# A change to a kernel

A Trainium2 kernel in raw Bass. Each change is traced through the code before it is run; then its result is given, and at the end why.

## The inputs

From the reference program:

~~~python
kernel_name = 'mk_gnn_resnorm_d4_gnn_r8_17ee26'
~~~

The reference program's inputs, by name, type and shape:

~~~text
x: float32 [6250, 64]
src: int32 [200000]
dst: int32 [200000]
edge_attr_32: float32 [200000, 32]
edge_attr_4: float32 [200000, 4]
edge_type_33: int32 [200000]
edge_type_64: int32 [200000]
L0_gnn_w1: float32 [32, 32]
L0_gnn_b1: float32 [32]
L0_gnn_w2: float32 [32, 1024]
L0_gnn_b2: float32 [1024]
L1_gnn_weight: float32 [8, 64, 64]
L1_gnn_w_comp: float32 [64, 8]
L1_gnn_loop_weight: float32 [64, 64]
L1_gnn_bias: float32 [64]
L2_gnn_weight: float32 [64, 64]
L2_gnn_bias: float32 [64]
L3_gnn_relation_emb: float32 [32, 64]
~~~

## The kernel

This version passes the check below. Parts that the changes do not touch are left out, as marked.

~~~python
from contextlib import ExitStack
import concourse.bass as bass
from concourse import mybir
ALU = mybir.AluOpType
ACT = mybir.ActivationFunctionType
F32 = mybir.dt.float32
I32 = mybir.dt.int32
U32 = mybir.dt.uint32
BF16 = mybir.dt.bfloat16
AX = mybir.AxisListType.X
P = 128
N, D, E = 6250, 64, 200000
# ... lines 13 to 15 left out
EP = 125
ET = E // EP
GS = 2 * P
BG = 8
BT = 2 * BG
NG = -(-(E + NC * (GS - 1)) // GS)
NB = -(-NG // BG)
NB += NB % 2
NG = NB * BG
NT = NG * 2
SLOTS = NG * GS
MUL, HID, SH, NBAS, NREL1 = 16, 32, 4, 8, 64
NREL3 = 32
HP = 3 * HID
RA = HP + 16
R_SH, R_SRC, R_LANE, R_COEF = HP, HP + 4, HP + 5, HP + 8
RB = 4
# ... lines 33 to 43 left out
class Chain:
    def __init__(self, eng, sem):
        self.eng, self.sem, self.n = eng, sem, 0
    def step(self, ins):
        self.n += 1
        ins.then_inc(self.sem, 1)
    def sync(self):
        self.eng.wait_ge(self.sem, self.n)
    def do(self, ins):
        self.step(ins)
        self.sync()
    def restart(self):
        self.eng.sem_clear(self.sem)
        self.n = 0
def hold(eng, turn, sem, val):
    eng.wait_ge(sem, val)
    eng.sem_inc(turn, 1)
def alloc(nc, ctx):
    def sb(name, shape, dt=F32):
        return ctx.enter_context(nc.sbuf_tensor(name, shape, dt))
# ... lines 64 to 68 left out
def rank_phase(nc, g, x, src, dst, rec_a, rec_b):
    with ExitStack() as ctx:
        sb, ps, sem = alloc(nc, ctx)
# ... lines 72 to 96 left out
        chain_s = sem("rank_chain")
# ... lines 98 to 118 left out
        def _(sp):
# ... lines 120 to 130 left out
            with sp.Fori(0, m_a) as m:
                sp.dma_start(ra[:, bass.ds(m, 1), :], fill[:, :]).then_inc(filled, 16)
            with sp.Fori(0, m_b) as m:
                sp.dma_start(rb[:, bass.ds(m, 1), :], fill_b[:, :]).then_inc(filled, 16)
# ... lines 135 to 206 left out
def stage_phase(nc, g, type33, stage_b):
    with ExitStack() as ctx:
        sb, _, sem = alloc(nc, ctx)
# ... lines 210 to 213 left out
        loaded, chain_s, packed, stored = (sem("st_" + n) for n in ("loaded", "chain", "packed", "stored"))
# ... lines 215 to 232 left out
def scatter_phase(nc, g, ea_t, ea4, type64, w1, b1, w_comp, rec_a):
    with ExitStack() as ctx:
        sb, ps, sem = alloc(nc, ctx)
        C = 16
# ... lines 237 to 240 left out
        M_ALL = HID + NBAS
# ... lines 242 to 246 left out
        rec = [sb(f"rec{q}", [EP, C, RA]) for q in range(2)]
# ... lines 248 to 261 left out
        chain_s = sem("s_chain")
# ... lines 263 to 268 left out
        turn = sem("s_turn")
        block = ctx.enter_context(nc.Block())
        @block.sync
        def _(sp):
# ... lines 273 to 276 left out
            with sp.Fori(0, NBLK // 2) as it:
                for q in range(2):
                    b = it * 2 + q
                    sp.wait_ge(edges_done, b + 1)
                    sp.dma_start(kinds[q][NREL1:K_ONE, :], ea_t[:, bass.ds(b * W, W)]).then_inc(in_loaded[q], 16)
                    sp.dma_start(t64[q][:, :], type64[:, bass.ds(b * W, W)].broadcast_to([NREL1, W])).then_inc(in_loaded[q], 16)
                    sp.wait_ge(sent[q], it * (16 * C) + 16)
                    sp.dma_start(rec[q][:, :, R_SH:R_SH + SH], ea4[:, bass.ds(b * C, C), :]).then_inc(sh_loaded[q], 16)
        @block.gpsimd
        def _(pool):
            for q in range(2):
                pool.dma_start(scrap[:, q, :], b1).then_inc(sent[q], 16)
            with pool.Fori(0, NBLK // 2) as it:
                for q in range(2):
# ... lines 291 to 294 left out
                    for j in range(C):
                        pool.indirect_dma_start(rec_a[:, :], bass.IndirectOffsetOnAxis(ap=slot[q][:, j:j + 1], axis=0),
                                                rec[q][:, j, :], None).then_inc(sent[q], 16)
# ... lines 298 to 300 left out
        def _(pe):
# ... lines 302 to 307 left out
            with pe.Fori(0, NBLK // 2) as it:
                for q in range(2):
# ... lines 310 to 313 left out
                    for j in range(C):
                        ins = pe.matmul(p_all[q][0:EP, j // 8, (j % 8) * M_ALL:(j % 8 + 1) * M_ALL], kinds[q][:, j * EP:(j + 1) * EP],
                                        w_all[:, :], start=True, stop=True)
                    ins.then_inc(edges_done, 1)
                    hold(pe, turn, hots, b + 1)
                    for k in range(2):
                        for j in range(C):
                            ins = pe.matmul(p_deg[k][:, 0:NC], ohl[:, k, j, :], ohh[:, k, j, :], start=False,
                                            stop=False, skip_group_check=True)
                    ins.then_inc(deg_done, 1)
        @block.scalar
        def _(act):
            act.sem_inc(acted, 4 * SEED)
            with act.Fori(0, NBLK // 2) as it:
                for q in range(2):
# ... lines 329 to 336 left out
                    for h in range(2):
                        act.activation(b4[:, h, :, 0:3 * HID].rearrange("p c (k m) -> p c k m", k=3),
                                       p4[:, h, :, 0:HID].unsqueeze(2).broadcast_to([EP, 8, 3, HID]), ACT.Silu).then_inc(acted, 1)
                    act.activation(r4[:, :, :, R_COEF:RA], p4[:, :, :, HID:M_ALL], ACT.Copy).then_inc(acted, 1)
# ... lines 341 to 400 left out
def bc(ap, shape):
    return ap.broadcast_to(shape)
# ... lines 403 to 407 left out
def norm_phase(nc, g, upd, scale, table, tag, bias=None, relu=False):
    with ExitStack() as ctx:
        sb, ps, sem = alloc(nc, ctx)
# ... lines 411 to 414 left out
        chain_s, var_done, root_done, x_done = both
# ... lines 416 to 418 left out
        def _(dve):
# ... lines 420 to 423 left out
            if bias is not None:
                ch.do(dve.tensor_tensor(upd[:, :, :], upd[:, :, :], bc(bias[:, :].unsqueeze(1), full), ALU.add))
# ... lines 426 to 428 left out
            ch.do(dve.tensor_reduce(stat[:, 0, :], y[:, :, :], AX, ALU.add))
            ch.do(dve.tensor_scalar(stat[:, 0, :], stat[:, 0, :], 1.0 / D, None, ALU.mult))
            ch.do(dve.tensor_tensor(y[:, :, :], y[:, :, :], bc(stat[:, 0, :].unsqueeze(2), full), ALU.subtract))
            ch.do(dve.tensor_tensor(upd[:, :, :], y[:, :, :], y[:, :, :], ALU.mult))
            ch.do(dve.tensor_reduce(stat[:, 1, :], upd[:, :, :], AX, ALU.add))
            ch.do(dve.tensor_scalar(stat[:, 2, :], stat[:, 1, :], 1.0 / D, LN_EPS, ALU.mult, ALU.add))
# ... lines 435 to 437 left out
            ch.do(dve.tensor_tensor(g["x"][:, :, :], y[:, :, :], bc(stat[:, 1, :].unsqueeze(2), full), ALU.mult))
# ... lines 439 to 449 left out
def times_phase(nc, g, src, weight, width, dst, tag, w=None):
    with ExitStack() as ctx:
        sb, ps, sem = alloc(nc, ctx)
        K = 7
        stage = sb("stage" + tag, [P, K, D])
        turned = sb("turned" + tag, [D, 8, P])
# ... lines 456 to 459 left out
        both = shared(g, ("staged", "turn_done", "copied", "out_done", "kept", "t_turn"))
        staged, turn_done, copied, out_done, kept, turn = both
# ... lines 462 to 471 left out
        def _(dve):
            dve.sem_inc(kept, 1)
            with dve.Fori(0, NC // K) as i:
                hold(dve, turn, kept, i + 1)
                dve.tensor_copy(stage[:, :, :], src[:, bass.ds(i * K, K), 0:D]).then_inc(staged, 1)
                hold(dve, turn, out_done, i + 1)
                dve.tensor_copy(dst[:, bass.ds(i * K, K), 0:width],
                                p_out[:, 0:K * width].rearrange("p (k d) -> p k d", d=width)).then_inc(kept, 1)
        @block.tensor
        def _(pe):
            pe.wait_ge(loaded, 16)
            with pe.Fori(0, NC // K) as i:
                hold(pe, turn, staged, i + 1)
                for k in range(K):
                    ins = pe.transpose(p_turn[:, k, :], stage[:, k, :], g["ident"][:, :])
                ins.then_inc(turn_done, 1)
                hold(pe, turn, copied, i + 1)
                for k in range(K):
                    ins = pe.matmul(p_out[:, k * width:(k + 1) * width], turned[:, k, :], w[:, :], start=True, stop=True)
                ins.then_inc(out_done, 1)
        @block.scalar
        def _(act):
            with act.Fori(0, NC // K) as i:
                hold(act, turn, turn_done, i + 1)
                act.activation(turned[:, 0:K, :], p_turn[:, 0:K, :], ACT.Copy).then_inc(copied, 1)
def all_blocks(eng, blocks, body):
    with eng.Fori(0, blocks // 2 - 1) as it:
        for q in range(2):
            body(it * 2 + q, q, it, 2)
    for q in range(2):
        body(blocks - 2 + q, q, blocks // 2 - 1, 1 - q)
def chunks(eng, gmap, word):
    v = eng.value_load(gmap[0:1, bass.ds(word, 1)], min_val=0, max_val=2 ** (CBITS * PACK) - 1)
    regs = [eng.to_reg((v >> (CBITS * f)) & (2 ** CBITS - 1)) for f in range(PACK)]
    return [eng.bass.s_assert_within(eng.snap(r), 0, NC - 1,
                                     skip_runtime_bounds_check_because="the map's entries are made with a minimum with NC - 1")
            for r in regs]
def add_groups(dve, ch, chunk, acc, part):
    for k, c in enumerate(chunk):
        at = acc[:, bass.ds(c, 1), :]
        ch.do(dve.tensor_tensor(at, at, part(k), ALU.add))
def product_phase(nc, g, x, w2, b2, rec_a, stage_b, rec_b, acc):
    with ExitStack() as ctx:
        sb, ps, sem = alloc(nc, ctx)
        COLS = 4 * MUL * MUL
        KH = HID + 1
        SB = ET // BT
        w2s, w_rest = sb("w2s", [KH, COLS]), sb("w_rest", [KH, COLS])
        w_part = [sb(f"w_part{k}", [KH, COLS], BF16) for k in range(3)]
        w_stack = [sb(f"w_stack{k}", [3 * KH, COLS], BF16) for k in range(2)]
        K3 = 3 * HID
        ident_b = sb("l0_ident_b", [P, P], BF16)
        rec = [sb(f"l0_rec{q}", [P, BT, RA]) for q in range(2)]
        idx = [sb(f"l0_idx{q}", [P, BT], U32) for q in range(2)]
        rcb = [sb(f"l0_rcb{q}", [EP, BT, RB]) for q in range(2)]
        hot = [sb(f"l0_hot{q}", [P, BT, P]) for q in range(2)]
        xg = [sb(f"l0_xg{q}", [P, BT, D]) for q in range(2)]
        feat = [sb(f"feat{q}", [P, BT, 6, MUL]) for q in range(2)]
# ... lines 530 to 535 stand in the diff
        p_rad = [ps(f"p_rad{q}", [P, COLS]) for q in range(3)]
        p_sum = ps("l0_sum", [P, BG, D])
# ... lines 538 to 546 stand in the diff
        def _(sp):
            sp.dma_start(w2s[0:HID, :], w2).then_inc(loaded, 16)
            sp.dma_start(w2s[HID:HID + 1, :], b2).then_inc(loaded, 16)
            sp.wait_ge(w_split, 1)
            for k, parts in enumerate(((0, 1, 2), (0, 1, 0))):
                for i, part in enumerate(parts):
                    sp.dma_start(w_stack[k][i * HID:(i + 1) * HID, :], w_part[part][0:HID, :]).then_inc(w_stacked, 16)
                    sp.dma_start(w_stack[k][K3 + i:K3 + i + 1, :], w_part[part][HID:KH, :]).then_inc(w_stacked, 16)
            def load(it, q):
                b = it * 2 + q
                sp.wait_ge(rec_used, b + 1)
                sp.dma_start(rec[q][:, :, :].rearrange("p (n k) r -> p n (k r)", k=2),
                             ra[:, bass.ds(b * BG, BG), :]).then_inc(rec_in[q], 16)
            for q in range(2):
                sp.dma_start(rcb[q][:, :, :], stage_b[:, q * BT:(q + 1) * BT, :]).then_inc(rcb_in[q], 16)
            with sp.Fori(0, SB // 2 - 1) as it:
                for q in range(2):
                    load(it, q)
                    sp.wait_ge(rcb_sent[q], it * (16 * BT) + 16 * BT)
                    sp.dma_start(rcb[q][:, :, :], stage_b[:, bass.ds((it * 2 + (q + 2)) * BT, BT), :]).then_inc(rcb_in[q], 16)
            with sp.Fori(SB // 2 - 1, NB // 2) as it:
                for q in range(2):
                    load(it, q)
# ... lines 570 to 576 stand in the diff
                ch.step(pool.tensor_copy(g["src_a"][:, bass.ds(b * BT, BT)], rec[q][:, :, R_SRC]))
                ch.step(pool.tensor_copy(g["lane_a"][:, bass.ds(b * BT, BT)], rec[q][:, :, R_LANE]))
                ch.sync()
                for j in range(BT):
                    pool.indirect_dma_start(xg[q][:, j, :], None, x[:, :],
# ... lines 582 to 622 stand in the diff
            pe.wait_ge(w_stacked, 12 * 16)
            pe.sem_inc(added, 1)
            pe.sem_inc(rad_done, 5)
            Q = BT // 4
            def turn_quad(b, q, k):
                hold(pe, turn, kept, b * Q + (k + SEED))
                for j in range(4):
                    part = rec[q][:, 4 * k + j, 0:HP].bitcast(BF16)
                    pe.transpose(p_turn[:, j, 0, :],
                                 part[:, 0:3 * HID], ident_b[:, :])
                    ins = pe.transpose(p_turn[:, j, 1, :], part[:, 3 * HID:6 * HID], ident_b[:, :])
                ins.then_inc(turned, 1)
            def tile(b, j):
                hold(pe, turn, tile_done, b * BT + (3 if j == 0 else j if j < 3 else j + 1))
                for i in range(2):
                    for h in range(2):
                        ins = pe.matmul(p_rad[j % 3][:, h * 512:(h + 1) * 512], hid_t[j // 4 % 2][0:K3 + 3 * (1 - i), j % 4, i, :],
                                        w_stack[i][0:K3 + 3 * (1 - i), h * 512:(h + 1) * 512], start=(i == 0), stop=(i == 1))
                ins.then_inc(rad_done, 1)
            def first_tiles(b, q, trip):
                hold(pe, turn, rec_in[q], trip * 16 + 16)
                turn_quad(b, q, 0)
                hold(pe, turn, kept, b * Q + (1 + SEED))
                tile(b, 0)
                turn_quad(b, q, 1)
                tile(b, 1)
                tile(b, 2)
            def body(b, q, it, left):
                for j in range(3, BT):
                    if j % 4 == 0:
                        hold(pe, turn, kept, b * Q + (j // 4 + 1 + SEED))
                    tile(b, j)
                    if j % 4 == 0 and j + 4 < BT:
                        turn_quad(b, q, j // 4 + 1)
                if left:
                    first_tiles(b + 1, 1 - q, it + q)
                hold(pe, turn, msg_done, b + 1)
                hold(pe, turn, added, b + 1)
                for j in range(BT):
                    ins = pe.matmul(p_sum[:, j // 2, :], hot[q][:, j, :], msg[:, j, :], start=(j % 2 == 0), stop=(j % 2 == 1))
                ins.then_inc(sum_done, 1)
            first_tiles(0, 0, 0)
            all_blocks(pe, NB, body)
        @block.vector
        def _(dve):
            ch = Chain(dve, chain_s)
            alpha = (2.0 * MUL) ** -0.5
            ch.step(dve.tensor_copy(ident_b[:, :], g["ident"][:, :]))
            for q in range(2):
                ch.step(dve.memset(hid_t[q][K3:K3 + 3, :, :, :], 1.0))
            ch.step(dve.memset(acc[:, :, :], 0.0))
            dve.wait_ge(loaded, 32)
            ch.step(dve.tensor_scalar(w2s[:, 0:MUL * MUL], w2s[:, 0:MUL * MUL], alpha, None, ALU.mult))
            ch.step(dve.tensor_scalar(w2s[:, MUL * MUL:COLS], w2s[:, MUL * MUL:COLS], alpha * 3.0 ** -0.5, None, ALU.mult))
            ch.sync()
            ch.do(dve.tensor_copy(w_part[0][:, :], w2s[:, :]))
            ch.do(dve.tensor_tensor(w_rest[:, :], w2s[:, :], w_part[0][:, :], ALU.subtract))
            ch.do(dve.tensor_copy(w_part[1][:, :], w_rest[:, :]))
            ch.do(dve.tensor_tensor(w_part[2][:, :], w_rest[:, :], w_part[1][:, :], ALU.subtract))
            dve.sem_inc(w_split, 1)
            ch.restart()
            dve.sem_inc(w_done, 1)
            lane3 = bc(g["row"][:, :].unsqueeze(1), [P, BT, P])
            dve.sem_inc(tile_done, 3)
            dve.sem_inc(rec_used, SEED)
            def hots(q, trip):
                dve.wait_ge(rec_in[q], trip * 16 + 16)
                ch.step(dve.tensor_tensor(hot[q][:, :, :], lane3, bc(rec[q][:, :, R_LANE:R_LANE + 1], [P, BT, P]), ALU.is_equal))
# ... lines 691 to 697 stand in the diff
                                          bc(w[:, 3].unsqueeze(2), [P, MUL, 3, MUL]),
                                          bc(f[:, j, 3:6, :].unsqueeze(1), [P, MUL, 3, MUL]), ALU.mult))
            def reduce(j, behind):
                dve.wait_ge(chain_s, ch.n - behind)
                ch.step(dve.tensor_reduce(red[:, j, :], prod[j % 3][:, :, :], AX, ALU.add))
# ... lines 703 to 708 stand in the diff
                dve.sem_inc(tile_done, 1)
                reduce(0, 2)
                dve.wait_ge(chain_s, ch.n - 1)
# ... lines 712 to 728 stand in the diff
                m1 = msg[:, :, MUL:D].rearrange("p t (w i) -> p t w i", i=3)
                ch.step(dve.tensor_tensor(msg[:, :, 0:MUL], red[:, :, 0:MUL], red[:, :, MUL:2 * MUL], ALU.add))
                ch.do(dve.tensor_tensor(m1, bc(red[:, :, 32:48].unsqueeze(3), [P, BT, MUL, 3]),
                                        bc(sh1.unsqueeze(2), [P, BT, MUL, 3]), ALU.mult))
                dve.sem_inc(rec_used, 1)
                ch.do(dve.tensor_tensor(msg[:, :, MUL:D], msg[:, :, MUL:D], red[:, :, 48:96], ALU.add))
                dve.sem_inc(msg_done, 1)
                if left:
                    hots(1 - q, it + q)
                def add(k):
                    if k == 0:
                        dve.wait_ge(sum_done, b + 1)
                    at = acc[:, bass.ds(chunk[k], 1), :]
                    ch.step(dve.tensor_tensor(at, at, p_sum[:, k:k + 1, :], ALU.add))
                if left:
                    first_tiles(b + 1, 1 - q, add)
                else:
                    for k in range(BG):
                        add(k)
                        ch.sync()
                ch.sync()
                dve.sem_inc(added, 1)
                ch.restart()
            hots(0, 0)
            first_tiles(0, 0)
            ch.sync()
            ch.restart()
            all_blocks(dve, NB, body)
            ch.do(dve.tensor_scalar(g["inv_out"][:, :], g["deg"][1][:, :], 1.0, None, ALU.max))
            ch.do(dve.reciprocal(g["inv_out"][:, :], g["inv_out"][:, :]))
def quad_blocks(eng, blocks, body):
    with eng.Fori(0, blocks // 4 - 1) as it:
        for u in range(4):
            body(it * 4 + u, u, it, 2)
    for u in range(4):
        body(blocks - 4 + u, u, blocks // 4 - 1, 1 if u < 3 else 0)
def relation_phase(nc, g, table, rec_a, z):
    with ExitStack() as ctx:
        sb, ps, sem = alloc(nc, ctx)
        idx = [sb(f"l1_idx{u}", [P, BT], U32) for u in range(4)]
        coef = [sb(f"coef{u}", [P, BT, NBAS]) for u in range(4)]
        hot = [sb(f"l1_hot{q}", [P, BT, P]) for q in range(2)]
        xg = [sb(f"l1_xg{u}", [P, BT, D]) for u in range(4)]
# ... lines 772 to 776 left out
        gathered = [sem(f"l1_gathered{u}") for u in range(4)]
        both = shared(g, ["h_" + n for n in ("row_ready", "coef_ready", "coef_used", "idx_ready", "hot_done", "outer_done", "sum_done",
                                             "turn", "chain", "added")])
        row_ready, coef_ready, coef_used, idx_ready, hot_done, outer_done, sum_done, turn, chain_s, added = both
# ... lines 781 to 784 left out
        def _(sp):
            sp.sem_inc(coef_ready, 4)
            with sp.Fori(0, NB // 4) as it:
                for u in range(4):
                    b = it * 4 + u
                    sp.wait_ge(coef_ready, b + 1)
                    for k in range(2):
                        sp.dma_start(coef[u][:, :, :].rearrange("p (n k) r -> p n k r", k=2)[:, :, k, :],
                                     ra[:, bass.ds(b * BG, BG), k, R_COEF:RA]).then_inc(coef_in[u], 16)
        @block.scalar
        def _(act):
            act.activation(p_row[:, 0:P], g["row"][:, :], ACT.Copy).then_inc(row_ready, 1)
            with act.Fori(0, NB // 4) as it:
                for u in range(4):
# ... lines 799 to 801 left out
                    act.activation(p_coef[u % 2][:, 0:BT * NBAS].rearrange("p (t n) -> p t n", n=NBAS), coef[u][:, :, :], ACT.Copy).then_inc(coef_ready, 1)
        @block.gpsimd
        def _(pool):
            with pool.Fori(0, NB // 4) as it:
                for u in range(4):
                    hold(pool, turn, idx_ready, it * 4 + (u + 1))
                    for j in range(BT):
                        pool.indirect_dma_start(xg[u][:, j, :], None, table[:, :],
                                                bass.IndirectOffsetOnAxis(ap=idx[u][:, j:j + 1], axis=0)).then_inc(gathered[u], 16)
                        if j % 8 == 7:
                            hold(pool, turn, gathered[u], it * (16 * BT) + 16 * (j + 1))
        @block.tensor
        def _(pe):
            pe.sem_inc(sum_done, SEED)
            with pe.Fori(0, NB // 2) as it:
                for q in range(2):
                    b = it * 2 + q
                    hold(pe, turn, hot_done, b + 1)
                    for k in range(BG):
                        hold(pe, turn, outer_done, b * BG + (k + 1))
                        hold(pe, turn, added, b * BG + (k + 1))
                        for j in range(2):
                            ins = pe.matmul(p_sum[k % 4][:, :], hot[q][:, 2 * k + j, :],
                                            outer[k % 3][:, j, :, :].rearrange("p b d -> p (b d)"), start=(j == 0), stop=(j == 1))
                        ins.then_inc(sum_done, 1)
        @block.vector
        def _(dve):
            ch = Chain(dve, chain_s)
# ... lines 830 to 834 left out
            dve.sem_inc(added, 4)
# ... lines 836 to 841 left out
            def body(b, u, it, left):
                chunk = []
                def add(k):
                    dve.wait_ge(sum_done, b * BG + (k + 1 + SEED))
                    at = z[:, bass.ds(chunk[k], 1), :]
                    ch.step(dve.tensor_tensor(at, at, p_sum[k % 4][:, :].unsqueeze(1), ALU.add))
                dve.wait_ge(gathered[u], it * (16 * BT) + 16 * BT)
                dve.wait_ge(coef_ready, b + 5)
                pc = p_coef[u % 2][:, 0:BT * NBAS].rearrange("p (t n) -> p t n", n=NBAS)
                for k in range(BG):
                    two = slice(2 * k, 2 * k + 2)
                    ch.step(dve.tensor_tensor(outer[k % 3][:, :, :, :], bc(pc[:, two, :].unsqueeze(3), [P, 2, NBAS, D]),
                                              bc(xg[u][:, two, :].unsqueeze(2), [P, 2, NBAS, D]), ALU.mult))
                    if k % PACK == 0:
                        chunk.extend(chunks(dve, g["map"][0], b * (BG // PACK) + k // PACK))
                    if k >= 2:
                        dve.wait_ge(chain_s, ch.n - 1)
                        add(k - 2)
                        dve.wait_ge(chain_s, ch.n - 1)
                    else:
                        ch.sync()
                    dve.sem_inc(outer_done, 1)
                    if k >= 3:
                        dve.sem_inc(added, 1)
                ch.sync()
                dve.sem_inc(coef_used, 1)
                if left == 2:
                    dve.tensor_copy(idx[u][:, :], g["src_a"][:, bass.ds((b + 4) * BT, BT)]).then_inc(idx_ready, 1)
                if left:
                    hots((u + 1) % 2, b + 1)
                for k in (BG - 2, BG - 1):
                    ch.sync()
                    add(k)
                ch.sync()
                dve.sem_inc(added, 3)
                ch.restart()
# ... lines 878 to 880 left out
def basis_phase(nc, g, z, wt, acc):
    with ExitStack() as ctx:
        sb, ps, sem = alloc(nc, ctx)
        K = NBAS * D // P
        w = sb("basis_w", [P, K, D])
        stage = sb("b_stage", [P, K, P])
        turned = sb("b_turned", [P, K, P])
        p_turn = ps("b_turn", [P, K, P])
        p_out = ps("b_out", [P, D])
        loaded, staged, turn_done, copied, out_done, kept, turn = (sem("b_" + n) for n in (
# ... lines 891 to 897 left out
        def _(dve):
            dve.sem_inc(kept, 1)
            with dve.Fori(0, NC) as i:
                hold(dve, turn, kept, i + 1)
                dve.tensor_copy(stage[:, :, :].rearrange("p k d -> p (k d)").unsqueeze(1), z[:, bass.ds(i, 1), :]).then_inc(staged, 1)
                hold(dve, turn, out_done, i + 1)
                at = acc[:, bass.ds(i, 1), :]
                dve.tensor_tensor(at, at, p_out[:, :].unsqueeze(1), ALU.add).then_inc(kept, 1)
        @block.tensor
        def _(pe):
            pe.wait_ge(loaded, 16)
            with pe.Fori(0, NC) as i:
                hold(pe, turn, staged, i + 1)
                for k in range(K):
                    ins = pe.transpose(p_turn[:, k, :], stage[:, k, :], g["ident"][:, :])
                ins.then_inc(turn_done, 1)
                hold(pe, turn, copied, i + 1)
                for k in range(K):
                    ins = pe.matmul(p_out[:, :], turned[:, k, :], w[:, k, :], start=(k == 0), stop=(k == K - 1))
                ins.then_inc(out_done, 1)
        @block.scalar
        def _(act):
            with act.Fori(0, NC) as i:
                hold(act, turn, turn_done, i + 1)
                act.activation(turned[:, :, :], p_turn[:, :, :], ACT.Copy).then_inc(copied, 1)
# ... lines 923 to 931 left out
def spread_phase(nc, g, table, acc):
    with ExitStack() as ctx:
        sb, ps, sem = alloc(nc, ctx)
        idx = [sb(f"l2_idx{u}", [P, BT], U32) for u in range(4)]
        hot = [sb(f"l2_hot{q}", [P, BT, P]) for q in range(2)]
        xg = [sb(f"l2_xg{u}", [P, BT, D]) for u in range(4)]
        p_sum = [ps(f"l2_sum{q}", [P, BG, D]) for q in range(2)]
        p_row = ps("l2_row", [P, 512])
        gathered = [sem(f"l2_gathered{u}") for u in range(4)]
        both = shared(g, ["h_" + n for n in ("row_ready", "idx_ready", "hot_done", "sum_done", "added", "turn", "chain")])
        row_ready, idx_ready, hot_done, sum_done, added, turn, chain_s = both
# ... lines 943 to 945 left out
        def _(act):
            act.activation(p_row[:, 0:P], g["row"][:, :], ACT.Copy).then_inc(row_ready, 1)
            for u in range(4):
                act.activation(idx[u][:, :], g["src_a"][:, u * BT:(u + 1) * BT], ACT.Copy).then_inc(idx_ready, 1)
            with act.Fori(0, NB // 4 - 1) as it:
                for u in range(4):
                    b = it * 4 + u
                    hold(act, turn, sum_done, b + 1)
                    act.activation(idx[u][:, :], g["src_a"][:, bass.ds((b + 4) * BT, BT)], ACT.Copy).then_inc(idx_ready, 1)
        @block.gpsimd
        def _(pool):
            with pool.Fori(0, NB // 4) as it:
                for u in range(4):
                    hold(pool, turn, idx_ready, it * 4 + (u + 1))
                    for j in range(BT):
                        pool.indirect_dma_start(xg[u][:, j, :], None, table[:, :],
                                                bass.IndirectOffsetOnAxis(ap=idx[u][:, j:j + 1], axis=0)).then_inc(gathered[u], 16)
                    hold(pool, turn, gathered[u], it * (16 * BT) + 16 * BT)
        @block.tensor
        def _(pe):
            with pe.Fori(0, NB // 4) as it:
                for u in range(4):
# ... lines 968 to 971 left out
                    for j in range(BT):
                        ins = pe.matmul(p_sum[u % 2][:, j // 2, :], hot[u % 2][:, j, :], xg[u][:, j, :], start=(j % 2 == 0),
                                        stop=(j % 2 == 1))
                    ins.then_inc(sum_done, 1)
        @block.vector
        def _(dve):
# ... lines 978 to 980 left out
            dve.sem_inc(added, SEED)
# ... lines 982 to 987 left out
            def body(b, u, it, left):
                if left:
                    hots((u + 1) % 2, b + 1)
                chunk = [c for w in range(BG // PACK) for c in chunks(dve, g["map"][0], b * (BG // PACK) + w)]
                dve.wait_ge(sum_done, b + 1)
                add_groups(dve, ch, chunk, acc, lambda k: p_sum[u % 2][:, k:k + 1, :])
                ch.restart()
                dve.sem_inc(added, 1)
# ... lines 996 to 998 left out
def scale_phase(nc, g, h, table):
    with ExitStack() as ctx:
# ... lines 1001 to 1003 left out
        chain_s, rooted, degreed, h_done = both
# ... lines 1005 to 1024 left out
def in_norm_phase(nc, g):
    with ExitStack() as ctx:
        _, _, sem = alloc(nc, ctx)
        chain_s = sem("in_chain")
# ... lines 1029 to 1043 left out
def load_src_order(nc, g, rec_b, rel_emb, rel_tab, rel_t):
    with ExitStack() as ctx:
        sb, ps, sem = alloc(nc, ctx)
        rec = sb("b_rec", [P, NG, 2, RB])
        sq = sb("rel_sq", [NREL3, D])
        p_rel = ps("p_rel", [D, NREL3])
        rec_in, rel_in = sem("ld_rec_in"), sem("ld_rel_in")
        both = shared(g, ("n_chain", "var_done", "root_done", "x_done"))
        chain_s, squared, rooted, turned = both
# ... lines 1053 to 1055 left out
        def _(sp):
            sp.dma_start(rel_tab[:, 0:D], rel_emb).then_inc(rel_in, 16)
            sp.dma_start(rec[:, :, :, :].rearrange("p n k r -> p n (k r)"),
                         rec_b.rearrange("(n p k) r -> p n (k r)", p=P, k=2)).then_inc(rec_in, 16)
        @block.tensor
        def _(pe):
            pe.wait_ge(rel_in, 16)
            pe.transpose(p_rel[:, :], rel_tab[:, 0:D], g["ident"][0:NREL3, 0:NREL3]).then_inc(turned, 1)
# ... lines 1064 to 1068 left out
        def _(dve):
# ... lines 1070 to 1075 left out
            dve.wait_ge(turned, 1)
            ch.step(dve.tensor_copy(rel_t[:, :], p_rel[:, :]))
            dve.wait_ge(rec_in, 16)
# ... lines 1079 to 1084 left out
def point_phase(nc, g, tab, parts, table, tag):
    with ExitStack() as ctx:
        sb, ps, sem = alloc(nc, ctx)
# ... lines 1088 to 1092 left out
        chain_s, squared, rooted, warped, done = both
# ... lines 1094 to 1125 left out
        def _(act):
# ... lines 1127 to 1130 left out
            act.activation(t[:, 5, :], t[:, 2, :], ACT.Exp, scale=-2.0).then_inc(warped, 1)
# ... lines 1132 to 1136 left out
def rows_phase(nc, g, rel_tab, rel_parts, lane_rel, rows_l, rows_r, list_i, list_e):
    with ExitStack() as ctx:
        sb, ps, sem = alloc(nc, ctx)
# ... lines 1140 to 1147 left out
        turned, chain_s, staged, split = both
# ... lines 1149 to 1151 left out
        def _(pe):
            for k, name in enumerate(("lane_b", "rel_b")):
                for c in range(n):
                    ins = pe.transpose(p_rows[k][:, c, :], g[name][:, c * P:(c + 1) * P], g["ident_b"][:, :])
                ins.then_inc(turned, 1)
        @block.vector
        def _(dve):
# ... lines 1159 to 1170 left out
            for k in range(2):
                dve.wait_ge(turned, k + 1)
# ... lines 1173 to 1187 left out
def hop_phase(nc, g, parts, rel_parts, lane_rel, rows_l, rows_r, list_i, list_e, table, acc, tag):
    with ExitStack() as ctx:
        sb, ps, sem = alloc(nc, ctx)
# ... lines 1191 to 1210 left out
        gathered = [sem(f"h_gathered{q}" + tag) for q in range(2)]
# ... lines 1212 to 1220 left out
        def _(sp):
            def lists(b, q):
                sp.dma_start(idx[q][:, :], list_i[:, bass.ds(b, 1), :].rearrange("p o w -> p (o w)")).then_inc(idx_in[q], 16)
            def edge_ends(b, q):
                sp.dma_start(ends[q][:, :, :].rearrange("p k w -> p (k w)"),
                             list_e[:, bass.ds(b, 1), :, :].rearrange("p o k w -> p (o k w)")).then_inc(ends_in[q], 16)
# ... lines 1227 to 1234 left out
            def body(b, q, it, left):
                if left == 2:
                    hold(sp, turn, tails_read, b + 2)
                    lists(b + 2, q)
                if left:
                    rows(b + 1, 3)
                if left == 2:
                    rows(b + 2, 1)
                    hold(sp, turn, ends_used, b + 2)
                    edge_ends(b + 2, q)
                    rows(b + 2, 2)
                    rows(b + 2, 0)
# ... lines 1247 to 1255 left out
        def _(pool):
            with pool.Fori(0, NW // 2) as it:
                for q in range(2):
                    b = it * 2 + q
                    hold(pool, turn, idx_in[q], it * 16 + 16)
                    for j in range(W):
                        if j % BT == 0:
                            hold(pool, turn, tails_used, b * HU + (j // BT + 1))
                        pool.indirect_dma_start(tg[q][:, j, :], None, table[:, :],
                                                bass.IndirectOffsetOnAxis(ap=idx[q][:, j:j + 1], axis=0)).then_inc(gathered[q], 16)
# ... lines 1266 to 1268 left out
        def _(pe):
            def words(b, u):
                return chunks(pe, g["map"][1], b * (N2 // PACK) + u)
            def pick(b, k, chunk):
# ... lines 1273 to 1281 left out
                for j in range(4):
                    ins = pe.matmul(p_rel[k % 2][:, j, 0:D + 2], rhot_t[u % 3][:, 4 * i + j, :], rel_parts[:, :], start=True, stop=True)
                ins.then_inc(picked, 1)
            def body(b, q, it, left):
                chunk = {}
                for u in range(HU):
                    if left:
                        for w in (u, u + HU):
                            chunk[w] = words(b + 1, w)
                    hold(pe, turn, added, b * HU + (u + 1))
                    hold(pe, turn, relu_done, b * HU + (u + 1))
                    for j in range(u * BT, u * BT + BT):
                        if j % HP8 == 0:
                            hold(pe, turn, edge_hot, b * (2 * HU) + (j // HP8 + 1))
                        ins = pe.matmul(p_sum[u % 2][:, j % BT // 2, :], hot[j // HP8 % 3][:, j % HP8, :], hg[:, j, 0:D],
                                        start=(j % 2 == 0), stop=(j % 2 == 1))
                        if j % HP8 == HP8 - 1:
                            ins.then_inc(sum_done, 1)
                    if left:
                        for k in range(2 * u, 2 * u + 2 if u < HU - 1 else Q):
                            pick(b + 1, k, chunk)
# ... lines 1303 to 1310 left out
        def _(act):
            def quads(b, which):
                for k in which:
                    hold(act, turn, picked, b * Q + (k + 1 + AHEAD))
                    act.activation(rg[:, 4 * k:4 * k + 4, :], p_rel[k % 2][:, :, 0:D + 2], ACT.Copy).then_inc(rel_taken, 1)
                    act.activation(hg[:, 4 * k:4 * k + 4, :], p_head[k % 3][:, :, 0:T_PICK], ACT.Copy).then_inc(taken, 1)
            def relations(u):
                for j in range(u * BT, u * BT + BT):
                    ins = act.activation(rg[:, j, 0:D], rg[:, j, 0:D], ACT.Copy, scale=sc[:, 19, j:j + 1])
                ins.then_inc(scaled, 1)
            def body(b, q, it, left):
                hold(act, turn, asked, b * (5 + HU) + 1)
                act.activation(sc[:, T:T + 2, :], sc[:, NORM:NORM + 2, :], ACT.Tanh).then_inc(told, 1)
                hold(act, turn, asked, b * (5 + HU) + 2)
                act.activation(sc[:, ROOTS:ROOTS + 2, :], sc[:, ROOTS_IN:ROOTS_IN + 2, :], ACT.Sqrt).then_inc(told, 1)
                hold(act, turn, asked, b * (5 + HU) + 3)
                act.activation(sc[:, SUB, :], sc[:, SUB_IN, :], ACT.Sqrt).then_inc(told, 1)
                hold(act, turn, asked, b * (5 + HU) + 4)
                act.activation(sc[:, LOG, :], sc[:, LOG_IN, :], ACT.Ln).then_inc(told, 1)
                hold(act, turn, asked, b * (5 + HU) + 5)
                relations(0)
                relations(1)
                for u in range(HU):
                    z = slice(u * BT, u * BT + BT)
                    hold(act, turn, asked, b * (5 + HU) + (6 + u))
                    act.activation(hg[:, z, 0:D], hg[:, z, 0:D], ACT.Relu).then_inc(relu_done, 1)
                    if u == 0:
                        relations(2)
                    elif left:
                        quads(b + 1, range(2 * u - 2, 2 * u))
                    if u == 1:
                        relations(3)
                if left:
                    quads(b + 1, range(2 * HU - 2, Q))
            act.activation(p_row[:, 0:P], g["row"][:, :], ACT.Copy).then_inc(row_ready, 1)
# ... lines 1346 to 1350 left out
        def _(dve):
# ... lines 1352 to 1357 left out
            dve.sem_inc(added, 2)
# ... lines 1359 to 1372 left out
            def hots(q, b, m):
                z = slice(m * HP8, m * HP8 + HP8)
                if m >= 3:
                    dve.wait_ge(sum_done, b * (2 * HU) + (m - 2))
# ... lines 1377 to 1384 left out
            def tails(q, it):
                dve.wait_ge(gathered[q], it * (16 * W) + 16 * W)
# ... lines 1387 to 1403 left out
            def body(b, q, it, left):
                h, t, r = hg, tg[q], rg
                def op(f):
                    for half in range(2):
# ... lines 1408 to 1416 left out
                        if ch.n > 1:
                            dve.wait_ge(chain_s, ch.n - 1)
# ... lines 1419 to 1538 left out
                def add_unit(u):
                    dve.wait_ge(sum_done, b * (2 * HU) + (2 * u + 2))
                    add_groups(dve, ch, chunk[u * BG:u * BG + BG], acc, lambda k: p_sum[u % 2][:, k:k + 1, :])
                    dve.sem_inc(added, 1)
                for u in range(HU):
# ... lines 1544 to 1552 left out
                    dve.wait_ge(scaled, b * HU + (u + 1))
# ... lines 1554 to 1575 left out
def unit_phase(nc, g, acc, ent, ent_from, ent_to, tab, tag):
    with ExitStack() as ctx:
        sb, ps, sem = alloc(nc, ctx)
        sq = sb("u_sq" + tag, [P, NC, D])
        t = sb("u_t" + tag, [P, 3, NC])
        kept = sem("u_kept" + tag)
        both = shared(g, ("u_chain", "u_squared", "u_rooted", "u_done"))
        chain_s, squared, rooted, done = both
# ... lines 1584 to 1586 left out
        def _(dve):
# ... lines 1588 to 1597 left out
            dve.wait_ge(kept, 16)
# ... lines 1599 to 1602 left out
        def _(sp):
            sp.dma_start(ent[:, :, :], ent_from.rearrange("(c p) d -> p c d", p=P)).then_inc(kept, 16)
            if ent_to is not None:
                sp.wait_ge(done, 1)
                store_nodes(sp, ent_to, ent, D, kept)
                sp.wait_ge(kept, 48)
# ... lines 1609 to 1631 left out
def run(nc, x, src, dst, ea_t, ea4, type33, type64, w1, b1, w2, b2, wt, w_comp, loop_w, bias1, w_l2, bias2, rel_emb, out):
    def dram(name, shape):
        return nc.dram_tensor(name, shape, F32, kind="Internal").ap()
    rec_a, rec_b = dram("rec_a", (SLOTS, RA)), dram("rec_b", (SLOTS, RB))
# ... lines 1636 to 1643 left out
        sb, _, _ = alloc(nc, top)
        g = {"nc": nc, "top": top, "sems": {}, "row": sb("row", [P, P]), "lane": sb("lane", [P, 1]),
             "ident": sb("ident", [P, P]), "inv_out": sb("inv_out", [P, NC]), "map": [None, sb("map1", [1, NG // PACK], I32)]}
        acc = sb("acc_nodes", [P, NC, D])
# ... lines 1648 to 1753 left out
~~~

## The check

Each version is built for the chip and then run in the instruction-level simulator with its race detector on. The run must end, and the outputs must be finite and agree with the reference within bounds. A version can fail by a data race, a semaphore race, a deadlock, NaN or inf, wrong values, a read of memory that it has not written, or a refusal by the build. The simulator fills memory that was never written with NaN and refuses most reads of bytes that still belong to an earlier tile.

## Change 1, to the kernel above

~~~diff
--- before.py
+++ after.py
@@ -530,6 +530,9 @@
         vec = sb("vec", [P, BT, 3 * MUL])
         hid_t = [sb(f"hid_t{q}", [3 * KH, 4, 2, P], BF16) for q in range(2)]
         prod = [sb(f"prod{k}", [P, 96, MUL]) for k in range(3)]
+        HALF = MUL // 2
+        DEALT = 4
+        dealt = sb("prod_dealt", [P, DEALT, 96, MUL])
         red = sb("red", [P, BT, 96])
         msg = sb("msg", [P, BT, D])
         p_turn = ps("l0_turn", [K3, 4, 2, P], BF16)
@@ -538,9 +541,11 @@
         loaded, rec_in = sem("l0_loaded"), [sem(f"rec_in{q}") for q in range(2)]
         gathered = [sem(f"l0_gathered{q}") for q in range(2)]
         rcb_in, rcb_sent = [sem(f"rcb_in{q}") for q in range(2)], [sem(f"rcb_sent{q}") for q in range(2)]
-        turned, kept, rad_done, tile_done, msg_done, sum_done, rec_used, w_done, turn, chain_s, pc, feat_done, w_split, w_stacked, added = (
+        (turned, kept, rad_done, tile_done, msg_done, sum_done, rec_used, w_done, turn, chain_s, pc, feat_done, w_split, w_stacked, added,
+         scaled, dealt_done, halved) = (
             sem("l0_" + n) for n in ("turned", "kept", "rad_done", "tile_done", "msg_done", "sum_done",
-                                     "rec_used", "w_done", "turn", "chain", "pool_chain", "feat_done", "w_split", "w_stacked", "added"))
+                                     "rec_used", "w_done", "turn", "chain", "pool_chain", "feat_done", "w_split", "w_stacked", "added",
+                                     "scaled", "dealt_done", "halved"))
         block = ctx.enter_context(nc.Block())
         ra = rec_a.rearrange("(n p k) r -> p n (k r)", p=P, k=2)
         @block.sync
@@ -570,7 +575,7 @@
         @block.gpsimd
         def _(pool):
             ch = Chain(pool, pc)
-            def one(it, q, scattering):
+            def features(it, q):
                 b = it * 2 + q
                 hold(pool, turn, rec_in[q], it * 16 + 16)
                 ch.step(pool.tensor_copy(idx[q][:, :], rec[q][:, :, R_SRC]))
@@ -582,41 +587,69 @@
                                             bass.IndirectOffsetOnAxis(ap=idx[q][:, j:j + 1], axis=0)).then_inc(gathered[q], 16)
                 hold(pool, turn, gathered[q], it * (16 * BT) + 16 * BT)
                 f, r = feat[q], rec[q]
-                x0 = xg[q][:, :, 0:MUL]
                 x1 = xg[q][:, :, MUL:D].rearrange("p t (u i) -> p t u i", i=3)
-                sh0, sh1 = r[:, :, R_SH:R_SH + 1], r[:, :, R_SH + 1:R_SH + SH]
+                sh1 = r[:, :, R_SH + 1:R_SH + SH]
                 v4 = vec[:, :, :].rearrange("p t (u i) -> p t u i", i=3)
-                ch.step(pool.tensor_tensor(v4, x1, bc(sh1.unsqueeze(2), [P, BT, MUL, 3]), ALU.mult))
-                ch.step(pool.tensor_tensor(f[:, :, 0, :], x0, bc(sh0, [P, BT, MUL]), ALU.mult))
-                ch.step(pool.tensor_copy(f[:, :, 2, :], x0))
-                for i in range(3):
-                    ch.step(pool.tensor_tensor(f[:, :, 3 + i, :], x1[:, :, :, i], bc(sh0, [P, BT, MUL]), ALU.mult))
-                ch.sync()
+                ch.do(pool.tensor_tensor(v4, x1, bc(sh1.unsqueeze(2), [P, BT, MUL, 3]), ALU.mult))
                 ch.do(pool.tensor_tensor(f[:, :, 1, :], v4[:, :, :, 0], v4[:, :, :, 1], ALU.add))
                 ch.do(pool.tensor_tensor(f[:, :, 1, :], f[:, :, 1, :], v4[:, :, :, 2], ALU.add))
                 pool.sem_inc(feat_done, 1)
                 ch.restart()
-                if scattering:
-                    hold(pool, turn, rcb_in[q], it * 16 + 16)
-                    for j in range(BT):
-                        pool.indirect_dma_start(rec_b[:, :], bass.IndirectOffsetOnAxis(ap=rcb[q][:, j, 3:4].bitcast(U32), axis=0),
-                                                rcb[q][:, j, :], None).then_inc(rcb_sent[q], 16)
-            with pool.Fori(0, SB // 2) as it:
-                for q in range(2):
-                    one(it, q, True)
+            def halves(b):
+                hold(pool, turn, dealt_done, b + 1)
+                for k in range(DEALT):
+                    o = dealt[:, k, :, :]
+                    ch.step(pool.tensor_tensor(o[:, :, 0:HALF], o[:, :, 0:HALF], o[:, :, HALF:MUL], ALU.add))
+                ch.sync()
+                pool.sem_inc(halved, 1)
+                ch.restart()
+            def scatters(it, q):
+                hold(pool, turn, rcb_in[q], it * 16 + 16)
+                for j in range(BT):
+                    pool.indirect_dma_start(rec_b[:, :], bass.IndirectOffsetOnAxis(ap=rcb[q][:, j, 3:4].bitcast(U32), axis=0),
+                                            rcb[q][:, j, :], None).then_inc(rcb_sent[q], 16)
+            features(0, 0)
+            scatters(0, 0)
+            with pool.Fori(0, SB // 2 - 1) as it:
+                features(it, 1)
+                halves(it * 2)
+                scatters(it, 1)
+                features(it + 1, 0)
+                halves(it * 2 + 1)
+                scatters(it + 1, 0)
+            features(SB // 2 - 1, 1)
+            halves(SB - 2)
+            scatters(SB // 2 - 1, 1)
             with pool.Fori(SB // 2, NB // 2) as it:
                 for q in range(2):
-                    one(it, q, False)
+                    features(it, q)
+                    halves(it * 2 + (q - 1))
+            halves(NB - 1)
             for q in range(2):
                 pool.wait_ge(rcb_sent[q], 16 * BT * (SB // 2))
         @block.scalar
         def _(act):
             act.sem_inc(kept, SEED)
-            with act.Fori(0, NB) as b:
+            def scaled_features(it, q):
+                hold(act, turn, rec_in[q], it * 16 + 16)
+                hold(act, turn, gathered[q], it * (16 * BT) + 16 * BT)
+                f, r = feat[q], rec[q]
+                x1 = xg[q][:, :, MUL:D].rearrange("p t (u i) -> p t i u", i=3)
+                act.activation(f[:, :, 2, :], xg[q][:, :, 0:MUL], ACT.Copy)
+                for j in range(BT):
+                    sh0 = r[:, j, R_SH:R_SH + 1]
+                    act.activation(f[:, j, 0, :], xg[q][:, j, 0:MUL], ACT.Copy, scale=sh0)
+                    ins = act.activation(f[:, j, 3:6, :], x1[:, j, :, :], ACT.Copy, scale=sh0)
+                ins.then_inc(scaled, 1)
+            def body(b, q, it, left):
                 for k in range(BT // 4):
                     hold(act, turn, turned, b * (BT // 4) + k + 1)
                     hold(act, turn, rad_done, b * BT + 4 * k + 1)
                     act.activation(hid_t[k % 2][0:K3, :, :, :], p_turn[:, :, :, :], ACT.Copy).then_inc(kept, 1)
+                if left:
+                    scaled_features(it + q, 1 - q)
+            scaled_features(0, 0)
+            all_blocks(act, NB, body)
         @block.tensor
         def _(pe):
             pe.wait_ge(w_done, 1)
@@ -691,7 +724,7 @@
             def products(b, q, j):
                 dve.wait_ge(rad_done, b * BT + (j + 1 + 5))
                 w = p_rad[j % 3][:, :].rearrange("p (a w u) -> p a w u", a=4, u=MUL)
-                f, o = feat[q], prod[j % 3]
+                f, o = feat[q], dealt[:, j - 1, :, :] if 1 <= j <= DEALT else prod[j % 3]
                 ch.step(dve.tensor_tensor(o[:, 0:48, :].rearrange("p (a w) u -> p a w u", a=3), w[:, 0:3],
                                           bc(f[:, j, 0:3, :].unsqueeze(2), [P, 3, MUL, MUL]), ALU.mult))
                 ch.step(dve.tensor_tensor(o[:, 48:96, :].rearrange("p (w i) u -> p w i u", i=3),
@@ -703,6 +736,7 @@
             EARLY = BG + 2
             def first_tiles(b, q, add=lambda k: None):
                 dve.wait_ge(feat_done, b + 1)
+                dve.wait_ge(scaled, b + 1)
                 products(b, q, 0)
                 products(b, q, 1)
                 dve.wait_ge(chain_s, ch.n - 2)
@@ -712,17 +746,26 @@
                 dve.sem_inc(tile_done, 1)
                 for j in range(2, EARLY):
                     products(b, q, j)
-                    reduce(j - 1, 2)
-                    dve.wait_ge(chain_s, ch.n - 1)
+                    mark = ch.n
+                    if j - 1 > DEALT:
+                        reduce(j - 1, 2)
+                    else:
+                        add(j - 2)
+                    dve.wait_ge(chain_s, mark)
                     dve.sem_inc(tile_done, 1)
-                    add(j - 2)
+                    if j - 1 > DEALT:
+                        add(j - 2)
+                    elif j - 1 == DEALT:
+                        dve.sem_inc(dealt_done, 1)
             def body(b, q, it, left):
                 for j in range(EARLY, BT):
                     products(b, q, j)
                     reduce(j - 1, 2)
                     dve.wait_ge(chain_s, ch.n - 1)
                     dve.sem_inc(tile_done, 1)
-                reduce(BT - 1, 0)
+                dve.wait_ge(halved, b + 1)
+                ch.step(dve.tensor_reduce(red[:, 1:1 + DEALT, :], dealt[:, :, :, 0:HALF], AX, ALU.add))
+                reduce(BT - 1, 1)
                 chunk = [c for w in range(BG // PACK) for c in chunks(dve, g["map"][0], b * (BG // PACK) + w)]
                 ch.sync()
                 sh1 = rec[q][:, :, R_SH + 1:R_SH + SH]
~~~

### Trace

**Step 1. The hunks, in order.**
- Allocation: adds `HALF = 8`, `DEALT = 4` and the SBUF tensor `dealt` [128, 4, 96, 16], fp32.
- Semaphores: adds `scaled`, `dealt_done` and `halved`.
- Pool: `one` becomes `features`, `halves` and `scatters`. Feature rows 0, 2 and 3 to 5 leave Pool. `halves` adds in place in `dealt`. The loops are re-nested.
- ACT: `scaled_features` writes `feat` rows 0, 2 and 3 to 5 from `xg` and `rec`. The loop becomes `all_blocks`.
- DVE `products`: tiles 1 to 4 write `dealt[:, j - 1]`.
- DVE `first_tiles`: waits on `scaled`, does no reduce for tiles 1 to 4, moves `add(j - 2)` before the chain wait for j = 2..5, and signals `dealt_done`.
- DVE `body`: waits on `halved`, does one reduce over `dealt`, and `reduce(BT - 1, 1)` replaces `reduce(BT - 1, 0)`.

**Step 2. Space.** `dealt` takes 4·96·16·4 = 24,576 bytes per partition. The phase's printed SBUF tensors come to 106,368 bytes before it and 130,944 after. The resident tensors are partly unseen, so the whole total cannot be formed. Against about 208 KiB nothing printed points to an overflow.

**Step 3. Pool trip counts.** ET = 1600, SB = 100, and NB = 104 if NC is 49. Features run 0, then 1..98 in the first loop (it = 0..48), then 99, then 100..103. Halves run 0..97, 98, then 99..102 in the second loop (`it * 2 + (q - 1)` gives 99, 100, 101, 102), then 103. Scatters for q = 0 run trips 0..49, and for q = 1 trips 0..48 and then 49. Each block gets each piece once, and the final `rcb_sent` wait matches.

**Step 4. Can Pool, SP, ACT and DVE wait in a ring?** Pool's `features(b+1)` needs `rec_in` for b+1, which SP gives once `rec_used` shows body b-1 past its message. `halves(b)` then needs `dealt_done` at b+1, set in DVE's `first_tiles(b)` inside body b-1. That needs `feat_done` and `scaled` for b, both earlier. SP waits for scatters of b before loading b+1, and those scatters sit behind `halves(b-1)`, which needs only rec b-1. DVE's wait on `halved` in body b needs `features(b+1)`, whose load waits for no body later than b-1. ACT's `scaled_features(b+1)` follows the four quads of b. No ring closes.

**Step 5. ACT's new reads and writes.** `hold(act, turn, rec_in[q], it * 16 + 16)` orders `rec`, and the `gathered[q]` wait at 256·(it+1) orders all 16 gathers into `xg`. For overwriting: the load of b+2 needs `rec_used` from body b (two buffers, the seed's definition being unseen). Body b follows `first_tiles(b)`, which holds `dve.wait_ge(scaled, b + 1)`. So `rec`, `xg` and `feat` are not reused early, and neither `rec_in` nor `gathered` advances past a pending ACT wait. The view "p t (u i) -> p t i u" gives [128, 3, 16] per j, the layout of the old three writes. The [P, 1] scale is legal for ACTIVATE. `scaled` rises on the last of the activations, on an engine the Trainium skill's PSUM page calls strict FIFO.
The call arguments: body 0 has q = 0 and gives (0, 1); body 1 gives (1, 0); body 102 gives (51, 1); body 103 gives none. These are right.

**Step 6. The dealt handoff.** At j = 5, `mark` is taken after `products(5)`, so the wait on it covers products 1 to 4 before `dve.sem_inc(dealt_done, 1)`. Pool then adds columns 8..15 into 0..7, syncs and signals `halved`. DVE waits for `halved` and reduces [128, 4, 96, 8] into `red[:, 1:5, :]`. The following `ch.sync()` comes before `first_tiles(b+1)` rewrites `dealt`. Values and order hold.

**Step 7. Chain counts around the last reduce and `prod`.** `reduce(BT - 1, 1)` waits for everything except the dealt reduce, so products(15) is complete. Tile 6 writes `prod[0]`, whose `reduce(0)` lies before the mark of j = 2. Tile 8 writes `prod[2]`, whose `reduce(5)` lies before the mark of j = 7. `tile_done` still rises 16 times per block, each after that tile's products. These counts close.

**Step 8. Does `add(0)` before `tile_done` block PE?** It waits for `sum_done` at b+1. PE reaches that after tiles 0, 1 and 2 of block b+1, whose `tile_done` thresholds 16(b+1)+3, +1 and +2 are all met by block b's increments plus the seed of 3. No block.

**Step 9. Are successive adds into `acc` still ordered?** `add(k)` does `at = acc[:, bass.ds(chunk[k], 1), :]` and `tensor_tensor(at, at, p_sum..., ALU.add)`, a read-modify-write. Before the change, each next trip ran `reduce(j - 1, 2)`, whose wait for `ch.n - 2` after two product steps included the previous add. For j = 2..5 that reduce is gone, and its wait goes with it.

With n as the chain count before `products(2)`:
- j = 2: the products take n+1 and n+2, mark = n+2, `add(0)` takes n+3, and the wait is for n+2.
- j = 3: the products take n+4 and n+5, mark = n+5, `add(1)` takes n+6, and only afterwards comes the wait for n+5.

Between `add(0)` and `add(1)` the last chain wait is n+2, which does not show that n+3 completed. The same holds for `add(1)` to `add(2)` and `add(2)` to `add(3)`. At j = 6 the restored `reduce(5, 2)` covers `add(3)`.

**Step 10. Does another wait supply that order?** `products(3)` waits on `rad_done`, a PE signal. The PE tile may depend on `tile_done`, but that is a sequencer increment behind no wait for n+3 and is no proof that n+3 completed. `sum_done` is waited on only at k = 0. Nothing carries the add's completion.

**Step 11. Do the addresses coincide?** There are 832 groups over about 49 node chunks, some 16 groups of 256 edges each, so consecutive groups of a block commonly have the same `chunk[k]`. `add(1)` then reads and rewrites the row that `add(0)` writes. The first occasion is `first_tiles(1, 1, add)` inside body 0.

**Step 12. Do the intervening products save it?** The Trainium skill's VectorE page says the DRAIN makes no same-engine read-after-write safe, though on silicon one intervening DVE op was measured to remove the stale read. Two product operations lie between, so the values may come out right. That measurement is not a semaphore order, and a race detector looks for one. The printed code guards its other accumulator updates explicitly: relation's `dve.wait_ge(chain_s, ch.n - 1)` before `add(k - 2)`, and `ch.do` in `add_groups`.

**Step 13. Weighing.** The handoff through `dealt`, the ACT features and the Pool nesting all close. The fault is the lost chain wait between adds 0 to 3, which recurs in every block after the first. The forecast is a data race on `acc`. What remains open is whether the detector accepts DVE order across two intervening instructions, in which case the version would pass.

Verdict before the run: it fails with a data race (chance of passing: 17 in 100).

### Result

The version failed with a data race.

~~~text
RaceCondition: Single-core race (core 0)
READ(acc_nodes) without proper synchronization with prior op WRITE(acc_nodes) which is DVE instruction #1719, but this READ is only synchronized with DVE instructions through #1718.
Prior Instruction I-3039 : DVE TensorTensor out=[dt.float32@acc_nodes_set:R[DVE_tmp_3044][[3136, 128], [1, 64]]] in=[dt.float32@acc_nodes_set:R[DVE_tmp_3044][[3136, 128], [1, 64]], dt.float32@l0_sum_set:[[512, 128], [1, 64]]] op=AluOpType.add  update:S[l0_chain]++1
Current Instruction I-3053 : DVE TensorTensor out=[dt.float32@acc_nodes_set:R[DVE_tmp_3058][[3136, 128], [1, 64]]] in=[dt.float32@acc_nodes_set:R[DVE_tmp_3058][[3136, 128], [1, 64]], dt.float32@l0_sum_set+64:[[512, 128], [1, 64]]] op=AluOpType.add  update:S[l0_chain]++1
~~~

## Trying a fix

Step 9 found this fault. The prior write, I-3039 (DVE #1719), reads `l0_sum_set` at its start and is `add(0)`; the current read, I-3053 at `+64`, is `add(1)`. Its sync reaches only #1718. A wait for `ch.n - 2` before each early add supplies the lost order.

~~~diff
--- before.py
+++ after.py
@@ -751,4 +751,5 @@
                         reduce(j - 1, 2)
                     else:
+                        dve.wait_ge(chain_s, ch.n - 2)
                         add(j - 2)
                     dve.wait_ge(chain_s, mark)
~~~

At j = 3 to 5 exactly two product steps follow the previous add, so `ch.n - 2` counts that add. At j = 2 it covers the steps before `products(2)`. From j = 6 `reduce(j - 1, 2)` gives the same wait. All counted steps are already issued, so no deadlock is added, and no space is taken. The remaining risk is a hidden fault in the ACT features or the `dealt` handoff, which the trace found closed. Chance of passing: 86 in 100.

The patched version passed the check.

The run confirms that the missing wait was what the check refused, and that the rest of the change passes with it; the patched version was not run on a chip. The patch cures the fault. It gives up the freedom of adds 0 to 3 to issue before the steps ahead of their trip's two products complete, and `first_tiles(0, 0)`, which adds nothing, waits too. The old reduces held the same waits, and the change's work split stays.

## Why change 1 failed

The deciding rule comes from the message: DVE program order does not count as synchronization, so each in-place add whose row may be that of the one before, as here with a row chosen at run time, needs a completion wait that covers it. Before the change that wait sat inside `reduce(j - 1, 2)` and protected an add that `reduce` itself never touches. The Trainium skill's VectorE page agrees that a same-engine read-after-write needs a wait, but it measured one intervening DVE op to remove the stale read. Two products intervene here, so likely only the checker objects; on a chip, not run.

The trace in hindsight. The forecast was right by the true cause. Steps 9 and 10 decided it, and both hold. The recount agrees: 24,576 bytes for `dealt`, 106,368 and 130,944 in total, 832 groups, and 16 `tile_done` increments per block. The row stride of 3136 in the message is 49 times 64, which confirms the NC the trace assumed. Step 5 rested on the unseen definition of SEED. The first result settles the doubt left open in step 13: the checker does not accept two intervening products as order. It left the `dealt` handoff and the ACT features open; the patched version keeps that code unchanged and passed the check.

To carry over. When a reduce or other step is removed from a DVE chain, list what its embedded wait covered beyond its own operands, and recount whether each in-place accumulation still waits for the one before it where the two may touch the same bytes.
